# A change to a kernel

A Trainium2 kernel in raw Bass. Each change is traced through the code before it is run; then its result is given, and at the end why.

## The inputs

From the reference program:

~~~python
kernel_name = 'mk_flamingo_gated_d1_seqx_r4_2f8323'
~~~

The reference program's inputs, by name, type and shape:

~~~text
x: float32 [16, 128, 1024]
ctx_4096: float32 [16, 128, 1024]
g_xattn: float32 [1]
g_ffn: float32 [1]
L0_xattn_Wq: float32 [1024, 1024]
L0_xattn_bq: float32 [1024]
L0_xattn_Wk: float32 [1024, 1024]
L0_xattn_bk: float32 [1024]
L0_ffn_A_w: float32 [512, 1024]
L0_ffn_B_w: float32 [1024, 512]
L0_ffn_Wq_w: float32 [16, 1024]
L0_ffn_keys: float32 [64, 16]
~~~

## The kernel

This version passes the check below. Parts that the changes do not touch are left out, as marked.

~~~python
import concourse.bass as bass
from concourse import mybir
from contextlib import ExitStack
class SelfSync:
    def __init__(self, eng, sem):
        self.eng, self.sem, self.n = eng, sem, 0
    def done(self, ins):
        self.n += 1
        ins.then_inc(self.sem, 1)
        self.eng.wait_ge(self.sem, self.n)
def gated_xattn_moe(nc, x, x_t, ctx, ctx_t, smalls, ident_d, wq_d, wk_d, a_t, b_t, router_w, keys_t, out):
    f32, f32r, i32 = mybir.dt.float32, mybir.dt.float32r, mybir.dt.int32
    ALU, ACT, AX = mybir.AluOpType, mybir.ActivationFunctionType, mybir.AxisListType
    P = 128
    T, D = x.shape
    KD = D // P
    NT = T // P
    H2 = D // 2
    Q4 = H2 // P
    NPR = T // D
    NS = 7 * NPR
    NPAIR = NT // 2
# ... lines 23 to 33 left out
    P1, P7, P2, P6, P5, P4, P3 = range(7)
# ... lines 35 to 40 left out
    with ctx_mgr:
        def sem(name):
            return ctx_mgr.enter_context(nc.semaphore(name))
        def sems(name, n):
            return [sem(f"{name}{i}") for i in range(n)]
        ctx_mgr.enter_context(nc.sbuf_tensor("arena", [P, 53200], f32))
        def at(name, kb, shape, dt=f32):
            return nc.alloc_sbuf_tensor_at(name, shape, dt, offset=BASE + int(kb * 1024))
# ... lines 49 to 70 left out
        A_AT = {P1: 64, P7: 96, P2: 80, P6: 16, P5: 0, P4: 32, P3: 48}
# ... lines 72 to 76 left out
        a1, a2, a3, a4 = (at(f"a{i + 1}", 160 + 8 * i, [P, Q4, H2]) for i in range(4))
        cbuf = at("cbuf", 196, [P, D])
        ct = at("ct", 196, [NT, P])
        xbuf = at("xbuf", 200, [P, D])
        cfree = [at(f"cfree{i}", 64 + 4 * i, [P, D]) for i in range(4)]
        C_OF_SLOT = {1: (0,), 2: (1,), 3: (2,), 4: (3,), 5: (4,), 6: (5,), 7: (6,), 8: (7, 8, 9), 9: (10, 11, 12, 13),
                     10: (14, 15)}
        def c_rows(t):
            return cfree[(t - 7) % 4] if 7 <= t < 15 else cbuf
        def c_turn(t):
            return (1 + (t - 7) % 4, (t - 7) // 4 + 1) if 7 <= t < 15 else (0, min(t, 7) + 1)
        XEARLY = 6
        xearly = [at(f"xearly{i}", (64, 68, 112, 116, 120, 124)[i], [P, D]) for i in range(XEARLY)]
        def x_rows(t):
            return xearly[t] if t < XEARLY else xbuf
        BT_AT = (16, 24, 0, 8, 32, 40, 48)
        bt = [at(f"bt{m}", BT_AT[m], [P, 2, 2, H2], f32r) for m in range(7)]
        bt_raw = [at(f"bt_raw{m}", BT_AT[m] + 4, [P, 2, H2]) for m in range(7)]
        o_u2 = at("o_u2", 56, [P, H2])
        o_p1 = at("o_p1", 58, [P, H2])
        o_e = at("o_e", 60, [P, H2])
        o_y = at("o_y", 126, [P, H2])
        sc = at("sc", 62, [P, 4, NE])
        gate = at("gate", 63, [P, 2, NE])
        art = at("art", 64, [P, 2, KD, 2, ZC], f32r)
        art_raw = at("art_raw", 82, [P, KD, 2, ZC])
        xnt = [at(f"xnt{i}", (100, 192)[i], [P, 2, KD, P], f32r) for i in range(2)]
        xt0 = at("xt0", 100, [P, KD, 2 * P])
# ... lines 105 to 110 stand in the diff
        b12 = at("b12", 136, [P, 2, 2, H2], f32r)
        b12_raw = at("b12_raw", 140, [P, 2, H2])
        ZA11, ZA12, ZA22, ZS3, ZS1, ZS2, ZS4 = range(7)
        Z_OF = {P1: ZA11, P7: ZS3, P2: ZA12, P6: ZS2, P5: ZS1, P4: ZA22, P3: ZS4}
        gb = at("gb", 128, [P, KD, 2 * P])
        xt1 = at("xt1", 136, [P, KD, 2 * P])
        cn = [at(f"cn{i}", 144 + 8 * i, [P, 2, D], f32r) for i in range(2)]
        cn_raw = [at(f"cn_raw{i}", 148 + 8 * i, [P, D]) for i in range(2)]
        cn0 = at("cn0", 100, [P, 2, D], f32r)
        cn0_raw = at("cn0_raw", 104, [P, D])
        xs = [at(f"xs{i}", 160 + 8 * i, [P, 2, D]) for i in range(3)]
        zg = at("zg", 184, [P, 2, NB])
        zr = at("zr", 188, [P, 2, KB, P])
        logits = at("logits", 200, [P, 2, P])
        probs = at("probs", 201, [P, 2, P])
        pt = at("pt", 202, [P, 2, 2, P], f32r)
        ident = little("ident", [P, P])
        ones = little("ones", [P, P])
        kt = little("kt", [RD, NE])
        c_bc = little("c_bc", [P, 2, P])
        small = little("small", [P, 2 * KD + 2])
        bq_c, bk_c = small[:, 0:KD], small[:, KD:2 * KD]
        tanh_g = little("tanh_g", [P, 2])
        neg_mean_w = little("neg_mean_w", [P, KD])
        row_sum_w = little("row_sum_w", [P, KD, 2])
# ... lines 136 to 155 left out
        neg_top = little("neg_top", [P, 1])
        gate_sum = little("gate_sum", [P, 3])
        ps = ctx_mgr.enter_context(nc.psum_tensor("ps", [P, 8, 512], f32))
        const_in, ident_in, rk_in, ones_set, tanh_done = (
            sem(n) for n in ("const_in", "ident_in", "rk_in", "ones_set", "tanh_done"))
        wq_in = [[sem(f"wq_in{i}{h}") for h in range(2)] for i in range(2)]
        wk_in = sems("wk_in", 4)
        sum_done, mean_done, wq_hi, wq_lo = (sem(n) for n in ("sum_done", "mean_done", "wq_hi", "wq_lo"))
        wk_hi, wk_lo, wk_used, u_acc, v_acc = (sem(n) for n in ("wk_hi", "wk_lo", "wk_used", "u_acc", "v_acc"))
        mt_done, mt_raw = sem("mt_done"), sem("mt_raw")
        uv_ready, uv_done, uv_set = sem("uv_ready"), sem("uv_done"), sem("uv_set")
        v_hi, v_lo = sem("v_hi"), sem("v_lo")
        btc_in, btc_set, btc_st = sem("btc_in"), sem("btc_set"), sem("btc_st")
        s_raw = sem("s_raw")
        l_hi, l_lo = sem("l_hi"), sem("l_lo")
        b_in = sems("b_in", 4)
        t3_set, t2_set, t1_set, t4_set = (sem(n) for n in ("t3_set", "t2_set", "t1_set", "t4_set"))
        ring_hi, ring_lo, ck_done, sl_done = (sem(n) for n in ("ring_hi", "ring_lo", "ck_done", "sl_done"))
        p1_set, e_set, c11_set, u2_set, u3_set, c22_set, u4_set, c21_set, c12_set = (
            sem(n) for n in ("p1_set", "e_set", "c11_set", "u2_set", "u3_set", "c22_set", "u4_set", "c21_set", "c12_set"))
        c11_st, c22_st, c21_st, c12_st = (sem(n) for n in ("c11_st", "c22_st", "c21_st", "c12_st"))
        c_in, xe_in = sems("c_in", 5), sems("xe_in", XEARLY)
        x_in, c_done, x_done, x1s_sum, x1s_mean = (
            sem(n) for n in ("x_in", "c_done", "x_done", "x1s_sum", "x1s_mean"))
        gb_in, xt_in = sem("gb_in"), sems("xt_in", 2)
# ... lines 181 to 186 stand in the diff
            sem(n) for n in ("sc_done", "cb_set", "max_done", "exp_done", "pt_done", "pt_hi", "pt_lo"))
        cn_hi, cn_lo, att_done, x1_set, mean_set, sq_done, ln_set, xn_set = (
            sem(n) for n in ("cn_hi", "cn_lo", "att_done", "x1_set", "mean_set", "sq_done", "ln_set", "xn_set"))
        xnt_done, xnt_hi, xnt_lo, z_done, top_done, e_done, zg_set = (
            sem(n) for n in ("xnt_done", "xnt_hi", "xnt_lo", "z_done", "top_done", "e_done", "zg_set"))
        zt_done, zr_set, zc_raw, zc_hi, zc_lo = (
            sem(n) for n in ("zt_done", "zr_set", "zc_raw", "zc_hi", "zc_lo"))
        o_done, op1_set, oe_set, oy_set, ou2_set, ou3_set, v11_set, v21_set, v12_set = (
            sem(n) for n in ("o_done", "op1_set", "oe_set", "oy_set", "ou2_set", "ou3_set", "v11_set", "v21_set",
                             "v12_set"))
        o11_set, o22_set, o21_set, o12_set = (sem(n) for n in ("o11_set", "o22_set", "o21_set", "o12_set"))
        o11_st, o22_st, o21_st, o12_st = (sem(n) for n in ("o11_st", "o22_st", "o21_st", "o12_st"))
        b12_in, ze_hi, ze_lo = sem("b12_in"), sem("ze_hi"), sem("ze_lo")
        dve_self, pool_self = sem("dve_self"), sem("pool_self")
        block = ctx_mgr.enter_context(nc.Block())
        def f(ap):
            return ap.bitcast(f32)
        def wait_wk_used(eng, n):
            half, k = divmod(n, KD)
            if k == KD - 1:
                eng.wait_ge(mt_done, 8 * (half + 1))
            else:
                eng.wait_ge(wk_used, n - half + 1)
        def wait_chunk_used(eng, s, k):
            if k == Q4 - 1:
                eng.wait_ge(sl_done, Q4 * (s + 1))
            else:
                eng.wait_ge(ck_done, (Q4 - 1) * s + k + 1)
        def right_raw(s):
            return {P1: bq[B11], P7: a3, P2: bq[B21], P6: a3, P5: bq[B12], P4: bq[B21], P3: bq[B22]}[s % 7]
        def wait_right(eng, s, k):
            pr, m = divmod(s, 7)
            if m in (P1, P2, P3):
                eng.wait_ge(b_in[{P1: B11, P2: B21, P3: B22}[m]], 16 * (pr + 1))
            else:
                eng.wait_ge({P7: t3_set, P6: t2_set, P5: t1_set, P4: t4_set}[m], 2 * pr + k // 2 + 1)
# ... lines 223 to 247 left out
        def o_banks(m, p=0):
            return {P1: 7, P7: 5, P2: 6, P6: 0, P5: 1, P4: 6, P3: 7}[m]
        @block.sync
        def _(sp):
# ... lines 252 to 312 left out
            def load_xs(p, i):
                t = 2 * p + i
                sp.dma_start(x_of(p, i), x[t * P:(t + 1) * P, :]).then_inc(xs_in[i], 16)
            def load_cb(p):
                sp.wait_ge(max_done, p)
                sp.dma_start(c_bc[:].rearrange("p i t -> p (i t)"),
                             c_d[2 * p:2 * p + 2, :].rearrange("i t -> (i t)").unsqueeze(0).to_broadcast([P, 2 * P]))\
                    .then_inc(cb_in, 16)
            def load_bt(m):
                row = {P1: (0, 0), P7: (2, 1), P2: (2, 0), P6: (0, 0), P5: (0, 1), P4: (2, 0), P3: (2, 1)}[m]
                n, h = row
                if m in (P1, P2, P3):
                    src = b_t[n * P:(n + 2) * P, h * H2:(h + 1) * H2].rearrange("(k p) n -> p k n", p=P)
                else:
                    src = bts_d[:, n:n + 2, h * H2:(h + 1) * H2]
                sp.dma_start(bt_raw[m][:], src).then_inc(bt_in[m], 16)
            sp.wait_ge(uv_done, 1)
            load_c(0)
            for s in range(NS):
# ... lines 332 to 335 left out
                if s == 8:
                    sp.wait_ge(c_done, 7)
                    load_c(15)
                    sp.wait_ge(sl_done, Q4 * 8)
# ... lines 340 to 345 left out
                if m == P6:
                    if pr + 1 < NPR:
# ... lines 348 to 351 left out
                if m == P5 and pr + 1 < NPR:
                    sp.wait_ge(ring_lo, 4 * (7 * pr + P5) + 4)
                    load_b(pr + 1, B12)
                if m == P4:
                    sp.wait_ge(ring_lo, 4 * (7 * pr + P4) + 4)
                    if pr + 1 < NPR:
                        load_b(pr + 1, B21)
                    else:
                        load_cn(0, 0)
                        load_bt(P1)
                        load_bt(P7)
                        sp.wait_ge(sl_done, Q4 * 12)
                        load_bt(P2)
                        load_bt(P6)
                    sp.wait_ge(c22_set, 4 * (pr + 1))
                    store_c(pr, 3, a2).then_inc(c22_st, 16)
                if m == P3:
                    if pr + 1 < NPR:
                        sp.wait_ge(ring_lo, 4 * (7 * pr + P3) + 4)
# ... lines 371 to 373 left out
                if m == P1 and pr > 0:
                    sp.wait_ge(c12_set, 4 * pr)
                    store_c(pr - 1, 1, a4).then_inc(c12_st, 16)
                if s == 9:
                    sp.wait_ge(sl_done, Q4 * 9)
                    load_xt(0)
                    sp.dma_start(rw[:], router_w).then_inc(rk_in, 16)
                    sp.wait_ge(t1_set, 2 * NPR)
                    sp.wait_ge(c11_st, 16)
                    sp.wait_ge(c21_st, 16)
                    load_gb(0)
                if s == 10:
                    sp.wait_ge(sl_done, Q4 * 10)
                    for h in range(2):
                        sp.dma_start(art_raw[:, :, h, 0:NB // 2],
                                     a_t[:, h * NB // 2:(h + 1) * NB // 2].rearrange("(k p) n -> p k n", p=P))\
                            .then_inc(art_in, 16)
                    sp.wait_ge(ring_lo, 4 * (7 + P5) + 4)
                    load_xt(1)
                if s == 11:
                    sp.wait_ge(c11_st, 32)
                    load_xs(0, 0)
                    load_xs(0, 1)
                    sp.wait_ge(sc_done, 1)
                    load_cn(0, 1)
                    load_gb(1)
# ... lines 400 to 417 stand in the diff
            load_bt(P3)
            def store_o(p, i, h, ready, done):
                t = 2 * p + i
                sp.wait_ge(ready, p + 1)
                sp.dma_start(out[t * P:(t + 1) * P, h * H2:(h + 1) * H2], x_of(p, i, h)).then_inc(done, 16)
            for p in range(NPAIR):
                if p == 1:
                    sp.wait_ge(c21_st, 32)
                    load_xs(2, 0)
                    load_xs(2, 1)
                if p >= 2 and p + 1 < NPAIR:
                    sp.wait_ge(o11_st, 16 * (p - 1))
                    sp.wait_ge(o12_st, 16 * (p - 1))
                    load_xs(p + 1, 0)
                    sp.wait_ge(o22_st, 16 * (p - 1))
                    sp.wait_ge(o21_st, 16 * (p - 1))
                    load_xs(p + 1, 1)
                if p + 2 < NPAIR:
                    sp.wait_ge(sc_done, p + 2)
                    load_xt(p + 2)
                    if p == 0:
                        sp.wait_ge(c12_st, 16 * NPR)
                    load_gb(p + 2)
                    load_cb(p + 2)
                    for i in range(2):
# ... lines 443 to 468 left out
        def _(pool):
            own = SelfSync(pool, pool_self)
            def tt(out_, a, b, op):
                return nc.gpsimd.tensor_tensor(out_, a, b, op)
# ... lines 473 to 486 left out
            def add_u3(pr, b):
# ... lines 488 to 492 left out
                tt(a3[:, b, :], a4[:, b, :], a2[:, b, :], ALU.add).then_inc(u3_set, 1)
# ... lines 494 to 498 left out
            for k in range(Q4):
                split_left(4, P5, k, lraw[P5])
            for k in range(Q4):
                split_left(5, P4, k, lraw[P4])
            for b in range(Q4):
                add_u3(0, b)
            for k in range(Q4):
                split_left(6, P3, k, lraw[P3])
            def split_cn(p, i):
                pool.wait_ge(cn_hi, cn_order(p, i))
                c, raw = att_cn(p, i), att_cn_raw(p, i)
                for h in range(2):
                    cols = slice(h * H2, (h + 1) * H2)
                    tt(c[:, 1, cols], raw[:, cols], f(c[:, 0, cols]), ALU.subtract).then_inc(cn_lo, 1)
# ... lines 513 to 518 left out
            split_cn(0, 1)
            split_cn(0, 0)
            def split_bt(m):
                pool.wait_ge(bt_hi, m + 1)
                for k in range(2):
                    tt(bt[m][:, 1, k, :], bt_raw[m][:, k, :], f(bt[m][:, 0, k, :]), ALU.subtract).then_inc(bt_lo, 1)
            pool.wait_ge(ring_lo, 4 * NS)
            split_bt(P1)
            split_bt(P7)
            split_bt(P2)
            split_bt(P6)
            split_cn(1, 1)
            split_cn(1, 0)
            split_bt(P5)
            split_bt(P4)
            split_bt(P3)
            for p in range(NPAIR):
# ... lines 536 to 574 left out
                if p + 2 < NPAIR:
                    split_cn(p + 2, 0)
                    split_cn(p + 2, 1)
# ... lines 578 to 581 left out
        def _(act):
            def copy(out_, in_, sem_):
                nc.scalar.activation(out_, in_, ACT.Copy).then_inc(sem_, 1)
            act.dma_start(small[:], smalls).then_inc(const_in, 16)
            def split_wk(n):
# ... lines 587 to 589 left out
                copy(wk[:, n % 3, 0, :], wk_raw[:, n % 4, :], wk_hi)
# ... lines 591 to 610 left out
            def take_m(p, b):
                act.wait_ge(mt_done, 8 * p + b + 1)
                to = ((q11, q21), (lraw[P2], lraw[P4]))[p][b // 4]
                copy(to[:, b % 4, :], ps[:, b, :], mt_raw)
# ... lines 615 to 618 left out
            def split_left(m, k, raw):
                copy(lhs[m][:, 0, k, :], raw[:, k, :], l_hi)
            def split_right(s, k):
# ... lines 622 to 624 left out
                copy(ring[:, k, 0, :], right_raw(s)[:, k, :], ring_hi)
# ... lines 626 to 660 left out
            copy(ones_r[:], ones[:], v_hi)
            copy(v_split[:, 0, :], v_bc[:], v_hi)
            def take_p1(pr):
# ... lines 664 to 667 left out
                for b in range(Q4):
                    act.wait_ge(sl_done, Q4 * (7 * pr + P1) + b + 1)
                    copy(a4[:, b, :], ps[:, (7 * pr + P1) % 2 * 4 + b, :], p1_set)
            def take_e(pr):
                if pr == 0:
                    act.wait_ge(s_raw, 2)
                else:
                    act.wait_ge(c22_st, 16 * pr)
                for b in range(Q4):
                    act.wait_ge(sl_done, Q4 * (7 * pr + P7) + b + 1)
                    copy(a2[:, b, :], ps[:, (7 * pr + P7) % 2 * 4 + b, :], e_set)
            def split_cn(p, i):
                act.wait_ge(cn_in[i], 16 * (p + 1))
                copy(att_cn(p, i)[:, 0, :], att_cn_raw(p, i)[:], cn_hi)
# ... lines 682 to 685 left out
            def exp(p):
                act.wait_ge(max_done, p + 1)
                for i in range(2):
                    nc.scalar.activation(probs[:, i, :], logits[:, i, :], ACT.Exp, bias=neg_max[:, i:i + 1],
                                         scale=SCALE, accum_out=row_sum[:, i:i + 1]).then_inc(exp_done, 1)
            def split_pt(p):
                act.wait_ge(pt_done, p + 1)
                copy(pt[:, 0, :, :].rearrange("p i t -> p (i t)"), ps[:, score_bank(p), 0:2 * P], pt_hi)
# ... lines 694 to 711 left out
            def split_xnt(p, i):
                for h in range(2):
                    act.wait_ge(xnt_done, 4 * p + 2 * i + h + 1)
                    copy(xnt[i][:, 0, 4 * h:4 * h + 4, :].rearrange("p k t -> p (k t)"), ps[:, xt_bank(p, i) + h, :], xnt_hi)
# ... lines 716 to 718 left out
            def split_art(ks):
                for k in ks:
                    copy(art[:, 0, k, :, 0:NB // 2], art_raw[:, k, :, 0:NB // 2], ar_hi)
            for s in range(NS):
# ... lines 723 to 741 left out
                if s == 12:
                    split_cn(0, 1)
                if s == 0:
                    act.wait_ge(uv_done, 1)
                    copy(uk[:], ps[:, 4, 0:KD + 1], uv_set)
                    act.wait_ge(uv_done, 2)
                    copy(v_bc[:].rearrange("p (h n) -> p h n", h=2), ps[:, 5:7, :], uv_set)
# ... lines 749 to 757 left out
                if s == 2:
                    for k in range(Q4):
                        split_left(P5, k, lraw[P5])
                if s == 3:
                    for k in range(Q4):
                        split_left(P4, k, lraw[P4])
                if s == 4:
                    act.wait_ge(s_raw, 4)
                    for k in range(Q4):
                        split_left(P3, k, lraw[P3])
                if s == 12:
                    split_cn(0, 0)
                if s == 11:
                    take_cb()
                    act.wait_ge(ct_done, 1)
                    nc.scalar.activation(ct[:], ps[0:NT, 1, 0:P], ACT.Identity, bias=uk[0:NT, KD:KD + 1])\
                        .then_inc(ct_set, 1)
                    split_right(12, 2)
                    act.wait_ge(r_done, 1)
                    copy(art[:, 0, :, :, NB // 2:ZC], ps[:, 0, :].rearrange("p (k c e) -> p k c e", k=KD, c=2), r_hi)
                    split_art(range(4, 5))
                    exp(0)
                if s + 1 < NS and s != 11:
                    split_right(s + 1, 2)
                if s < NT - XEARLY:
                    load_x(XEARLY + s)
                if s == 11:
                    split_pt(0)
                    split_art(range(5, KD))
            def split_bt(m):
                act.wait_ge(bt_in[m], 16)
                copy(bt[m][:, 0, :, :], bt_raw[m][:], bt_hi)
            for m in (P1, P7, P2, P6):
# ... lines 791 to 812 stand in the diff
                        act.wait_ge(zt_done, 2 * (NPAIR - 1) + i + 1)
                        copy(z_end[:, i, 0].rearrange("p k t -> p (k t)"), ps[:, zt_bank(NPAIR - 1, i), :], ze_hi)
                    break
                if p >= 1:
                    q = p - 1
                    take_zr(q, 0)
                    act.wait_ge(zr_set, 2 * q + 1)
                    if q >= 1:
                        act.wait_ge(o_done, o_count(q - 1, P2))
                    copy(zs[:, ZA11:ZA12 + 1, 0].rearrange("p m k t -> p m (k t)"),
                         zr[:, 0].rearrange("p (m k) t -> p m (k t)", m=2), zc_hi)
                    take_zr(q, 1)
                    act.wait_ge(zr_set, 2 * q + 2)
                    if q >= 1:
                        act.wait_ge(o_done, 7 * q)
                    copy(zs[:, ZA22, 0], zr[:, 1, 2:4], zc_hi)
                if p >= 1:
                    act.wait_ge(zc_raw, 2 * q + 1)
# ... lines 831 to 836 stand in the diff
                         zs_raw[:, ZS1:ZS4 + 1, 1].rearrange("p m k t -> p m (k t)"), zc_hi)
                if p + 1 < NPAIR:
                    square(p + 1, 0)
                    square(p + 1, 1)
                if p == NPAIR - 1:
                    exp_top(p, 0)
                    exp_top(p, 1)
                if p >= 1:
                    act.wait_ge(o_done, o_count(q, P1))
                    if q >= 1:
                        act.wait_ge(ou2_set, q)
                        act.wait_ge(v11_set, q)
                    copy(o_p1[:], ps[:, o_banks(P1, q), :], op1_set)
                if p < NPAIR - 1:
                    exp_top(p, 0)
                if p + 1 < NPAIR:
                    normalize(p + 1, 0)
                if p + 1 == NPAIR - 1:
                    normalize(p + 1, 1)
                if p == 0:
                    split_bt(P3)
                if p >= 1:
                    act.wait_ge(o_done, o_count(q, P7))
                    if q >= 1:
                        act.wait_ge(o22_set, q)
                    copy(o_e[:], ps[:, o_banks(P7, q), :], oe_set)
                if p < NPAIR - 1:
                    exp_top(p, 1)
                if 1 <= p < NPAIR - 2:
                    split_cn(p + 2, 0)
                if 1 <= p < NPAIR - 1:
                    act.wait_ge(o_done, o_count(q, P5))
                    if q >= 1:
                        act.wait_ge(o22_set, q)
                    copy(o_y[:], ps[:, o_banks(P5, q), :], oy_set)
                if p + 1 < NPAIR:
                    split_xnt(p + 1, 0)
                if p + 1 < NPAIR - 1:
                    normalize(p + 1, 1)
                if p == 0:
                    split_cn(p + 2, 0)
                if 1 <= p < NPAIR - 2:
                    split_cn(p + 2, 1)
                if p == NPAIR - 2:
                    act.wait_ge(b12_in, 16)
                    copy(b12[:, 0, :, :], b12_raw[:], bt_hi)
                if p + 1 < NPAIR:
                    split_xnt(p + 1, 1)
                if p == 0:
                    split_cn(p + 2, 1)
        @block.vector
        def _(dve):
            own = SelfSync(dve, dve_self)
            def tt(out_, a, b, op):
                return nc.vector.tensor_tensor(out_, a, b, op)
# ... lines 892 to 991 left out
            def bank(pr, m, b):
                return ps[:, (7 * pr + m) % 2 * 4 + b, :]
            def take_c11(pr, b):
# ... lines 995 to 1000 left out
                dve.wait_ge(p1_set, Q4 * pr + b + 1)
                dve.wait_ge(sl_done, Q4 * (7 * pr + P2) + b + 1)
                nc.vector.scalar_tensor_tensor(a1[:, b, :], bank(pr, P2, b), uk[:, b:b + 1], a4[:, b, :],
                                               ALU.add, ALU.add).then_inc(c11_set, 1)
            def take_u2(pr, b):
                if b == 0:
                    dve.wait_ge(c11_set, Q4 * pr + Q4)
                dve.wait_ge(sl_done, Q4 * (7 * pr + P6) + b + 1)
                tt(a4[:, b, :], bank(pr, P6, b), a4[:, b, :], ALU.add).then_inc(u2_set, 1)
            def take_c22(pr, b):
                dve.wait_ge(u3_set, Q4 * pr + b + 1)
                dve.wait_ge(sl_done, Q4 * (7 * pr + P5) + b + 1)
                nc.vector.scalar_tensor_tensor(a2[:, b, :], bank(pr, P5, b), uk[:, 4 + b:5 + b], a3[:, b, :],
                                               ALU.add, ALU.add).then_inc(c22_set, 1)
            def take_u4(pr, b):
                if b == 0:
                    dve.wait_ge(u2_set, Q4 * pr + Q4)
                nc.vector.scalar_tensor_tensor(a4[:, b, :], bank(pr, P5, b), uk[:, b:b + 1], a4[:, b, :],
                                               ALU.add, ALU.add).then_inc(u4_set, 1)
            def take_c21(pr, b):
                if b == 0:
                    dve.wait_ge(c22_set, Q4 * pr + Q4)
                dve.wait_ge(sl_done, Q4 * (7 * pr + P4) + b + 1)
                nc.vector.scalar_tensor_tensor(a3[:, b, :], bank(pr, P4, b), uk[:, 4 + b:5 + b], a3[:, b, :],
                                               ALU.add, ALU.add).then_inc(c21_set, 1)
            def take_c12(pr, b):
# ... lines 1027 to 1033 stand in the diff
                                               accum_out=c_cols[:, t:t + 1]).then_inc(c_done, 1)
            def softmax_head(p):
                if p == 0:
                    dve.wait_ge(cb_set, 1)
                else:
                    dve.wait_ge(sc_done, p + 1)
                    dve.wait_ge(cb_in, 16 * p)
                    dve.wait_ge(exp_done, 2 * p)
                for i in range(2):
                    last = nc.vector.scalar_tensor_tensor(
                        logits[:, i, :], ps[:, score_bank(p), i * P:(i + 1) * P],
                        rs1[:, 2 * p + i:2 * p + i + 1], c_bc[:, i, :], ALU.mult, ALU.add)
                own.done(last)
                row_max = ps[:, score_bank(p), 3 * P:3 * P + 2]
                own.done(nc.vector.tensor_reduce(row_max, logits[:], AX.X, ALU.max))
                nc.vector.tensor_scalar(neg_max[:], row_max, -SCALE, None, ALU.mult).then_inc(max_done, 1)
            def split_pt(p):
                dve.wait_ge(pt_hi, p + 1)
                tt(pt[:, 1, :, :].rearrange("p i t -> p (i t)"), ps[:, score_bank(p), 0:2 * P],
                   f(pt[:, 0, :, :]).rearrange("p i t -> p (i t)"), ALU.subtract).then_inc(pt_lo, 1)
                dve.wait_ge(exp_done, 2 * p + 2)
                own.done(nc.vector.reciprocal(att_scale[:, 0, :], row_sum[:]))
                own.done(nc.vector.tensor_scalar(att_scale[:, 1, :], att_scale[:, 0, :], tanh_g[:, 0:1], None, ALU.mult))
            def add_attended(p, i):
                dve.wait_ge(att_done, 2 * p + i + 1)
                dve.wait_ge(xs_in[i], 16 * (p + 1))
# ... lines 1060 to 1074 left out
            def split_xnt(p, i):
                for h in range(2):
                    dve.wait_ge(xnt_hi, 4 * p + 2 * i + h + 1)
                    tt(xnt[i][:, 1, 4 * h:4 * h + 4, :].rearrange("p k t -> p (k t)"), ps[:, xt_bank(p, i) + h, :],
                       f(xnt[i][:, 0, 4 * h:4 * h + 4, :]).rearrange("p k t -> p (k t)"), ALU.subtract)\
                        .then_inc(xnt_lo, 1)
# ... lines 1081 to 1090 left out
            def gate_z(p, i):
# ... lines 1092 to 1101 left out
                elif i == 0:
                    dve.wait_ge(c12_st, 16 * NPR)
                nc.vector.tensor_tensor(
# ... lines 1105 to 1107 left out
                    ALU.mult).then_inc(zg_set, 1)
# ... lines 1109 to 1119 left out
            def take_o21(p):
                dve.wait_ge(o_done, o_count(p, P4))
                dve.wait_ge(v21_set, p + 1)
                tt(x_of(p, 1, 0), ps[:, o_banks(P4, p), :], x_of(p, 1, 0), ALU.add).then_inc(o21_set, 1)
            def take_o12(p):
                dve.wait_ge(o_done, o_count(p, P3))
                dve.wait_ge(v12_set, 2 * p + 2)
                tt(x_of(p, 0, 1), ps[:, o_banks(P3, p), :], x_of(p, 0, 1), ALU.add).then_inc(o12_set, 1)
            for s in range(NS):
# ... lines 1129 to 1131 left out
                if m == P5:
                    for b in range(Q4):
                        take_u2(pr, b)
                if m == P4:
# ... lines 1136 to 1141 left out
                if m == P3:
# ... lines 1143 to 1148 left out
                if s == 0:
# ... lines 1150 to 1152 left out
                    tt(lraw[P5][:], lraw[P4][:], q21[:], ALU.add).then_inc(s_raw, 1)
                if s + 1 < NS:
                    split_right(s + 1, 0)
                if s == 11:
                    dve.wait_ge(x_done, NT)
                    dve.wait_ge(u2_set, Q4 * NPR)
# ... lines 1159 to 1165 left out
                if s == 0:
                    dve.wait_ge(s_raw, 2)
                    tt(lraw[P6][:], lraw[P5][:], q11[:], ALU.subtract).then_inc(s_raw, 1)
# ... lines 1169 to 1174 left out
                if s == 0:
                    dve.wait_ge(s_raw, 3)
                    dve.wait_ge(l_hi, 12)
                    tt(lraw[P3][:], lraw[P2][:], lraw[P6][:], ALU.subtract).then_inc(s_raw, 1)
# ... lines 1179 to 1196 left out
            for b in range(Q4):
                take_c12(NPR - 1, b)
            split_xnt(0, 0)
            def add_p1(q):
                dve.wait_ge(op1_set, q + 1)
                row = x_of(q, 0).rearrange("p (h n) -> p h n", h=2)
                tt(row, row, o_p1[:].unsqueeze(1).to_broadcast([P, 2, H2]), ALU.add).then_inc(v11_set, 1)
            def add_p7(q):
                dve.wait_ge(oe_set, q + 1)
                own.done(tt(o_e[:], o_e[:], o_p1[:], ALU.add))
                row = x_of(q, 1).rearrange("p (h n) -> p h n", h=2)
                tt(row, row, o_e[:].unsqueeze(1).to_broadcast([P, 2, H2]), ALU.add).then_inc(v21_set, 1)
            def add_p6(q):
                dve.wait_ge(o_done, o_count(q, P6))
                dve.wait_ge(v11_set, q + 1)
                dve.wait_ge(v21_set, q + 1)
                to = xs[q % 3][:].rearrange("p i (h n) -> p (i h) n", h=2)[:, 1:4, :]
                tt(to, ps[:, o_banks(P6, q), :].unsqueeze(1).to_broadcast([P, 3, H2]), to, ALU.add)\
                    .then_inc(ou2_set, 1)
            def add_p5(q):
                dve.wait_ge(o_done, o_count(q, P5))
                dve.wait_ge(ou2_set, q + 1)
                to = xs[q % 3][:, :, H2:D]
                tt(to, ps[:, o_banks(P5, q), :].unsqueeze(1).to_broadcast([P, 2, H2]), to, ALU.add)\
                    .then_inc(o22_set, 1)
            def add_p4(q):
                dve.wait_ge(o_done, o_count(q, P4))
                dve.wait_ge(ou2_set, q + 1)
                tt(x_of(q, 1, 0), ps[:, o_banks(P4, q), :], x_of(q, 1, 0), ALU.add).then_inc(o21_set, 1)
            def add_p3(q):
# ... lines 1227 to 1237 stand in the diff
                top_scores(p, 0)
# ... lines 1239 to 1244 stand in the diff
                if p >= 1:
# ... lines 1246 to 1253 stand in the diff
            def split_z_end(i):
                dve.wait_ge(ze_hi, i + 1)
                tt(z_end[:, i, 1].rearrange("p k t -> p (k t)"), ps[:, zt_bank(p, i), :],
                   f(z_end[:, i, 0]).rearrange("p k t -> p (k t)"), ALU.subtract).then_inc(ze_lo, 1)
            split_xnt(p, 1)
            for i in range(2):
                top_scores(p, i)
                gate_z(p, i)
            add_p1(q)
            take_o11(q)
            split_z_end(0)
            add_p7(q)
            split_z_end(1)
            add_p6(q)
            add_p5(q)
            add_p4(q)
            add_p3(q)
            for n, (i, h, done) in enumerate(((0, 0, o11_set), (0, 1, o12_set), (1, 0, o21_set))):
                dve.wait_ge(o_done, 7 * p + n + 1)
                tt(x_of(p, i, h), ps[:, end_bank(i, h), :], x_of(p, i, h), ALU.add).then_inc(done, 1)
            for e in range(2):
                dve.wait_ge(o_done, 7 * p + 4 + e)
                cols = slice(e * H2 // 2, (e + 1) * H2 // 2)
                to = x_of(p, 1, 1)[:, cols]
                tt(to, ps[:, end_bank(1, 1, e), cols], to, ALU.add).then_inc(o22_set, 1)
        @block.tensor
        def _(pe):
# ... lines 1281 to 1309 left out
            def wait_bank(s, b):
# ... lines 1311 to 1315 left out
                else:
# ... lines 1317 to 1323 left out
                    pe.wait_ge((p1_set, e_set, c11_set, u2_set, u4_set, c21_set, c12_set)[m], Q4 * pr + b + 1)
            def slot_chunk(s, k):
# ... lines 1326 to 1329 left out
                for b in range(Q4):
# ... lines 1331 to 1334 left out
                                                ring[:, k, c, :], start=(k == 0 and q == 0),
                                                stop=(k == Q4 - 1 and q == 2))
                    if k == Q4 - 1:
                        last.then_inc(sl_done, 1)
                if k < Q4 - 1:
                    last.then_inc(ck_done, 1)
            def biases():
                pe.wait_ge(uv_ready, 1)
                for b in range(4):
                    pe.wait_ge(mt_raw, 12 + b + 1)
                for i in range(KD):
                    nc.tensor.matmul(ps[:, 4, i:i + 1], acc_u[:, i * P:(i + 1) * P], ones[:, 0:1],
                                     start=True, stop=True)
                nc.tensor.matmul(ps[:, 4, KD:KD + 1], ones[:], kb_part[:], start=True, stop=True).then_inc(uv_done, 1)
            def bias_rows():
                pe.wait_ge(v_lo, 1)
                for h in range(2):
                    for c in range(2):
                        last = nc.tensor.matmul(ps[:, 5 + h, :], ones_r[:], v_split[:, c, h * H2:(h + 1) * H2],
                                                start=(c == 0), stop=(c == 1))
                last.then_inc(uv_done, 1)
            def scores(p, part=range(2)):
                b = score_bank(p)
                pe.wait_ge(gb_in, 16 * (p + 1))
                pe.wait_ge(xt_in[p > 0], 16 * max(p, 1))
                if p == 0:
# ... lines 1361 to 1367 stand in the diff
                for i in part:
                    cols = slice(i * P, (i + 1) * P)
                    for k in range(KD):
                        last = nc.tensor.matmul(ps[:, b, cols], xt[:, k, cols], gb[:, k, cols],
                                                start=(k == 0), stop=(k == KD - 1))
                if part[-1] == 0:
                    return
                if p == 0:
                    pe.wait_ge(c_done, 2)
                    for i in range(2):
                        last = nc.tensor.transpose(ps[:, b, (2 + i) * P:(3 + i) * P],
                                                   c_cols[:, i:i + 1].to_broadcast([P, P]), ident[:])
                last.then_inc(sc_done, 1)
            def transpose_probs(p):
                pe.wait_ge(exp_done, 2 * p + 2)
                for i in range(2):
                    last = nc.tensor.transpose(ps[:, score_bank(p), i * P:(i + 1) * P], probs[:, i, :], ident[:])
                last.then_inc(pt_done, 1)
            def attend(p, i):
                pe.wait_ge(pt_lo, p + 1)
                pe.wait_ge(cn_lo, 2 * cn_order(p, i))
                b, c_t = att_bank(p, i), att_cn(p, i)
                for h in range(2):
                    for q, (a, c) in enumerate(HILO):
                        last = nc.tensor.matmul(ps[:, b + h, :], pt[:, a, i, :], c_t[:, c, h * H2:(h + 1) * H2],
                                                start=(q == 0), stop=(q == 2))
# ... lines 1394 to 1402 left out
            def experts_in(p, i, part=range(48)):
                for n in part:
                    half, q, kk, h = n // 24, n // 8 % 3, n // 2 % 4, n % 2
                    if n == 0:
                        pe.wait_ge(xnt_lo, 4 * p + 2 * i + 2)
                    k = 4 * half + kk
                    a, c = HILO[q]
                    last = nc.tensor.matmul(ps[:, 2 * i + h, 0:ZC], xnt[i][:, a, k, :], art[:, c, k, h, :],
                                            start=(n < 2), stop=(n >= 46))
                if part[-1] == 47:
                    last.then_inc(z_done, 1)
            def transpose_z(p, i):
                pe.wait_ge(zg_set, 2 * p + i + 1)
# ... lines 1416 to 1419 left out
            def out_product(p, m):
                if p == 0:
                    pe.wait_ge(bt_lo, 2 * m + 2)
                pe.wait_ge(zc_lo, 4 * p + {P1: 1, P7: 3, P2: 1, P6: 4, P5: 4, P4: 2, P3: 4}[m])
# ... lines 1424 to 1435 left out
            for s in range(1, NS):
                for k in range(Q4):
                    slot_chunk(s, k)
                    if s == 11 and k == 1:
                        scores(0)
                        pe.wait_ge(c_done, NT)
                        nc.tensor.transpose(ps[0:NT, 1, 0:P], c_cols[:], ident[:]).then_inc(ct_done, 1)
                        pe.wait_ge(rk_in, 32)
                        for c in range(KD):
                            last = nc.tensor.matmul(ps[:, 0, c * NE:(c + 1) * NE], rw[:, c * P:(c + 1) * P], kt[:],
                                                    start=True, stop=True)
                        last.then_inc(r_done, 1)
                    if s == 11 and k == 3:
                        transpose_probs(0)
                    if s == 13 and k == 1:
                        pe.wait_ge(c21_set, Q4 * NPR - 2)
                        attend(0, 0)
                        pe.wait_ge(c21_set, Q4 * NPR)
                        attend(0, 1)
            pe.wait_ge(x1_set, 2)
            scores(1, range(1))
            transpose_xn(0, 0)
            scores(1, range(1, 2))
            transpose_xn(0, 1)
            for p in range(NPAIR - 1):
                q = p - 1
# ... lines 1462 to 1480 stand in the diff
                    out_product(q, P1)
                pe.wait_ge(x1_set, 2 * (p + 1) + 1)
                experts_in(p, 1)
                if p >= 1:
                    pe.wait_ge(x1_set, 2 * (p + 1) + 2)
                    out_product(q, P7)
                    out_product(q, P2)
                    pe.wait_ge(zg_set, 2 * p + 1)
                    out_product(q, P6)
                    out_product(q, P5)
                    pe.wait_ge(o11_set, q + 1)
                    out_product(q, P4)
                    pe.wait_ge(op1_set, q + 1)
                    out_product(q, P3)
                if p == 0:
                    scores(2, range(1))
                    pe.wait_ge(zg_set, 1)
                    transpose_xn(1, 0)
                    scores(2, range(1, 2))
                    transpose_xn(1, 1)
                else:
                    pe.wait_ge(ou2_set, q + 1)
                    pe.wait_ge(oy_set, q + 1)
                    transpose_xn(p + 1, 0)
                    if p + 2 < NPAIR:
                        scores(p + 2)
                        pe.wait_ge(zg_set, 2 * p + 2)
# ... lines 1508 to 1517 left out
            experts_in(p, 0)
            experts_in(p, 1)
# ... lines 1520 to 1528 left out
            out_product(q, P5)
            pe.wait_ge(o11_set, q + 1)
            out_product(q, P4)
            pe.wait_ge(op1_set, q + 1)
            out_product(q, P3)
            pe.wait_ge(bt_lo, 16)
            right = ((bt[P1], b12), (bt[P2], bt[P3]))
# ... lines 1536 to 1551 left out
def kernel(x, ctx_4096, g_xattn, g_ffn, L0_xattn_Wq, L0_xattn_bq, L0_xattn_Wk, L0_xattn_bk,
# ... lines 1553 to 1556 left out
    B, S, D = x.shape
# ... lines 1558 to 1576 left out
~~~

## The check

Each version is built for the chip and then run in the instruction-level simulator with its race detector on. The run must end, and the outputs must be finite and agree with the reference within bounds. A version can fail by a data race, a semaphore race, a deadlock, NaN or inf, wrong values, a read of memory that it has not written, or a refusal by the build. The simulator fills memory that was never written with NaN and refuses most reads of bytes that still belong to an earlier tile.

## Change 1, to the kernel above

~~~diff
--- before.py
+++ after.py
@@ -105,6 +105,7 @@
         xn = at("xn", 108, [P, D])
         xn_last = at("xn_last", 128, [P, D])
         rw = at("rw", 108, [RD, D])
+        c12_part = at("c12_part", 92, [P, H2])
         zs = at("zs", 112, [P, 7, 2, 2, P], f32r)
         zs_raw = at("zs_raw", 112, [P, 7, 2, 2, P])
         z_end = at("z_end", 128, [P, 2, 2, KB, P], f32r)
@@ -181,6 +182,7 @@
         cn_in, xs_in = sems("cn_in", 2), sems("xs_in", 2)
         art_in, r_done, r_hi, r_lo, ar_hi, ar_lo = (
             sem(n) for n in ("art_in", "r_done", "r_hi", "r_lo", "ar_hi", "ar_lo"))
+        c12_out = sem("c12_out")
         ct_done, ct_set, spill_st, cb_in = (sem(n) for n in ("ct_done", "ct_set", "spill_st", "cb_in"))
         bt_in, bt_hi, bt_lo = sems("bt_in", 7), sem("bt_hi"), sem("bt_lo")
         sc_done, cb_set, max_done, exp_done, pt_done, pt_hi, pt_lo = (
@@ -400,18 +402,18 @@
                 if s == 13:
                     sp.wait_ge(ct_set, 1)
                     sp.dma_start(c_d, ct[:]).then_inc(spill_st, 16)
-                    sp.wait_ge(sl_done, Q4 * 13)
-                    load_bt(P5)
-                    load_bt(P4)
-                    sp.wait_ge(spill_st, 16)
-                    load_cb(1)
-                    sp.wait_ge(c22_st, 32)
-                    load_xs(1, 0)
-                    load_xs(1, 1)
                     sp.wait_ge(ring_lo, 4 * NS)
                     load_cn(1, 1)
             sp.wait_ge(att_done, 1)
             load_cn(1, 0)
+            sp.wait_ge(spill_st, 16)
+            load_cb(1)
+            sp.wait_ge(c22_st, 32)
+            load_xs(1, 0)
+            load_xs(1, 1)
+            sp.wait_ge(sl_done, Q4 * 13)
+            load_bt(P5)
+            load_bt(P4)
             sp.wait_ge(c12_set, 4 * NPR)
             store_c(NPR - 1, 1, a4).then_inc(c12_st, 16)
             sp.wait_ge(sl_done, Q4 * NS)
@@ -791,22 +793,23 @@
                 split_bt(m)
             square(0, 0)
             square(0, 1)
+            act.wait_ge(sl_done, Q4 * (7 * (NPR - 1) + P3) + 1)
+            copy(c12_part[:], ps[:, 4, :], c12_out)
             normalize(0, 0)
-            split_bt(P5)
+            split_cn(1, 1)
             split_xnt(0, 0)
             normalize(0, 1)
-            split_bt(P4)
-            split_cn(1, 1)
+            split_cn(1, 0)
+            exp(1)
             act.wait_ge(spill_st, 16)
             split_xnt(0, 1)
-            split_cn(1, 0)
             def take_zr(p, i):
                 act.wait_ge(zt_done, 2 * p + i + 1)
                 if i == 0 and p >= 1:
                     act.wait_ge(zc_lo, 4 * p)
                 copy(zr[:, i, :, :].rearrange("p k t -> p (k t)"), ps[:, zt_bank(p, i), :], zr_set)
             for p in range(NPAIR + 1):
-                if p + 1 < NPAIR:
+                if 1 <= p < NPAIR - 1:
                     exp(p + 1)
                 if p == NPAIR:
                     for i in range(2):
@@ -831,6 +834,9 @@
                     copy(zs[:, ZS3, 0], zs_raw[:, ZS3, 1], zc_hi)
                 if p + 1 < NPAIR:
                     split_pt(p + 1)
+                if p == 0:
+                    split_bt(P5)
+                    split_bt(P4)
                 if p >= 1:
                     act.wait_ge(zc_raw, 2 * q + 2)
                     copy(zs[:, ZS1:ZS4 + 1, 0].rearrange("p m k t -> p m (k t)"),
@@ -1027,7 +1033,11 @@
                 if b == 0:
                     dve.wait_ge(u4_set, Q4 * pr + Q4)
                 dve.wait_ge(sl_done, Q4 * (7 * pr + P3) + b + 1)
-                tt(a4[:, b, :], bank(pr, P3, b), a4[:, b, :], ALU.add).then_inc(c12_set, 1)
+                if pr == NPR - 1 and b == 0:
+                    dve.wait_ge(c12_out, 1)
+                    tt(a4[:, b, :], c12_part[:], a4[:, b, :], ALU.add).then_inc(c12_set, 1)
+                else:
+                    tt(a4[:, b, :], bank(pr, P3, b), a4[:, b, :], ALU.add).then_inc(c12_set, 1)
             def c_column(t):
                 dve.wait_ge(c_in[c_turn(t)[0]], 16 * c_turn(t)[1])
                 nc.vector.scalar_tensor_tensor(c_rows(t)[:], c_rows(t)[:], 1.0, v_bc[:], ALU.mult, ALU.mult,
@@ -1227,11 +1237,9 @@
                 dve.wait_ge(o_done, o_count(q, P3))
                 dve.wait_ge(o22_set, q + 1)
                 tt(x_of(q, 0, 1), ps[:, o_banks(P3, q), :], x_of(q, 0, 1), ALU.add).then_inc(o12_set, 1)
-            split_xnt(0, 1)
             for p in range(NPAIR - 1):
                 softmax_head(p + 1)
-                if p >= 1:
-                    split_xnt(p, 1)
+                split_xnt(p, 1)
                 split_pt(p + 1)
                 add_attended(p + 1, 0)
                 add_attended(p + 1, 1)
@@ -1239,6 +1247,8 @@
                 norm2(p + 1)
                 gate_z(p, 0)
                 top_scores(p, 1)
+                if p == 0:
+                    split_xnt(1, 0)
                 gate_z(p, 1)
                 if p >= 1:
                     take_o11(p - 1)
@@ -1246,8 +1256,8 @@
                     take_ou2(p - 1)
                 if p >= 1:
                     take_o21(p - 1)
-                split_xnt(p + 1, 0)
                 if p >= 1:
+                    split_xnt(p + 1, 0)
                     take_o12(p - 1)
             p = NPAIR - 1
             q = p - 1
@@ -1361,7 +1371,7 @@
                     pe.wait_ge(ident_in, 16)
                     pe.wait_ge(u2_set, Q4 * NPR)
                 elif p == 1:
-                    pe.wait_ge(c12_set, Q4 * (NPR - 1) + 1)
+                    pe.wait_ge(c12_out, 1)
                 else:
                     pe.wait_ge(pt_lo, p)
                 xt = xt0 if p == 0 else xt1
@@ -1462,19 +1472,21 @@
                 if p == 0:
                     pe.wait_ge(ar_lo, KD)
                     pe.wait_ge(r_lo, 1)
-                experts_in(p, 0, range(0, 8))
+                experts_in(p, 0, range(0, 12))
                 if p == 1:
                     transpose_z(0, 0)
                     transpose_z(0, 1)
-                experts_in(p, 0, range(8, 32))
+                experts_in(p, 0, range(12, 32))
                 transpose_probs(p + 1)
-                experts_in(p, 0, range(32, 48))
+                experts_in(p, 0, range(32, 44 if p == 0 else 48))
                 if p >= 1:
                     pe.wait_ge(zr_set, 2 * q + 2)
                 attend(p + 1, 0)
                 if p == 0:
                     pe.wait_ge(c12_set, Q4 * NPR)
                 attend(p + 1, 1)
+                if p == 0:
+                    experts_in(p, 0, range(44, 48))
                 if p >= 1:
                     if p >= 2:
                         pe.wait_ge(o12_set, q)
~~~

### Trace

1. Hunks in order.
- `c12_part` at 92 KiB, [128, 512] f32, so 92 to 94 KiB.
- New semaphore `c12_out`.
- sync queue: the loads of bt[P5], bt[P4], cb(1) and xs(1, *) move from s == 13 to after `load_cn(1, 0)`.
- scalar queue: copy of PSUM bank 4 to `c12_part`; split_cn(1,1) and split_cn(1,0) move earlier ahead of the pair loop, and `exp(1)` moves before it; split_bt(P5), split_bt(P4) move into p == 0 after split_pt(1).
- `take_c12` reads `c12_part` for the last round, b = 0.
- vector: split_xnt(0,1) goes behind softmax_head(1); split_xnt(1,0) sits between top_scores(0,1) and gate_z(0,1).
- PE: scores(1) waits on `c12_out`; experts_in(0,0) is cut at 12, 32, 44, 48.

2. Sizes: KD = D/128, H2 = D/2, Q4 = H2/128. Four banks of 512 columns and `out` halves give H2 = 512, D = 1024, KD = 8, Q4 = 4. T/D = NPR, and the code uses s up to 13, `c11_st` 32 and `c22_st` 32, so NPR = 2, NS = 14, NT = 16, NPAIR = 8.

3. Bytes of `c12_part`: 92 to 94. Which printed buffers cover it? A_AT[P2] = 80 to 96 (if a left operand is 16 KiB: [P,2,Q4,H2] is 16 KiB), so P2's left split covers 80 to 96. cfree 64 to 80. art: [P,2,8,2,ZC]; `art_raw` begins at 82 and `art` at 64, so art is at most 18 KiB (ZC = 144) and art_raw [P,8,2,144] is 9 KiB: 82 to 91. xnt[0] and xt0 begin at 100. P7's left is 96 to 112. So 92 to 94 is inside lhs[P2] only, among printed buffers. ZC check: NB/2 + NE/2-like tail; NB = KB*128 = 512 with zg 184 to 188 being [P,2,512]; NB/2 = 256 then? art [P,2,8,2,ZC] with ZC > 256 would be 32 KiB+ and reach 64 + 2*8*2*ZC*4 = 64 + 128*ZC bytes.

4. That corrects step 3. zg [P,2,NB] at 184 and zr at 188: zr is [P,2,KB,128]; `ps[:, zt_bank, :]` of 512 columns fills KB*128, so KB = 4. zr is 4 KiB, 188 to 192. NB can be at most 512. art of ZC columns takes 128*ZC bytes. The split copy `ps[:, 0, :].rearrange("p (k c e)", k=KD, c=2)` has e = 512/16 = 32, so ZC = NB/2 + 32, and NE = 64. The out_product uses a K of D-like halves; NB = 512 gives KB = 4 and ZC = 288. Then art is 36,864 bytes = 36 KiB: 64 to 100, ending exactly where xnt[0] starts at 100. art_raw is [P,8,2,288]*4 = 18 KiB: 82 to 100, exactly the c = 1 half of art.

5. So 92 to 94 lies inside art's second plane, art[:, 1], which is 82 to 100. Row k of that plane is 2*288*4 = 2,304 bytes. Offset of 92 from 82 is 10,240 bytes, so k = 4 starts at 9,216 (91 KiB), k = 5 at 11,520. 92 to 94 is plane bytes 10,240 to 12,288: the second half of k = 4 (bytes 10,240 to 11,520) and the first 768 bytes of k = 5. Within k = 4, h = 0 spans 9,216 to 10,368 and h = 1 spans 10,368 to 11,520.
Does the scalar copy therefore overwrite the low part of the router/down weights?

6. Who writes and reads these bytes? `art_raw` is loaded at s == 10. Scalar's `split_art` reads art_raw and writes art[:, 0]; another engine (a left-out region, `ar_lo`) computes art[:, 1] = art_raw - f(art[:, 0]) in place. PE waits `ar_lo` >= KD and `r_lo` >= 1 before experts_in(0, 0), whose n with c = 1 reads `art[:, c, k, h, :]` for all k and h. It reads 288 columns of each of k = 4 and k = 5, for every p from 0 to 7.
The scalar copy waits `sl_done >= 4*(7 + 6) + 1 = 53`. P3 is index 6, s = 13. Scalar's queue has already run split_art(5..7) at s == 11, so `ar_lo` for these rows may come before or after; either way nothing reloads art.

7. The alternative must be tested: is NB really 512? `load` takes a_t[:, h*NB/2 : ...] as two DMAs of [P, KD, NB/2]. zg is [P, 2, NB] at 184, zr at 188: NB of 512 fits exactly 4 KiB. zr's evacuation `copy(zr[:, i].rearrange("p k t -> p (k t)"), ps[:, zt_bank, :])` takes the full bank of 512, so KB*128 = 512. `zs_raw`'s two-row pieces and zr[:, 1, 2:4] give KB = 4. KB counts 128-wide blocks of the z row, and `zg` transposes to `zr`; b_t rows (n..n+2)*128 with n = 0 or 2 are 4*128 = 512 rows. Hence NB = KB*128 = 512 is fixed unless a left-out line defines it otherwise. The accumulator `ps[:, 2*i+h, 0:ZC]` with ZC = 288 fits a bank; two halves of 256 give z's 512, plus 2*32 = 64 scores. `sc` [P,4,64] is 1 KiB at 62, gate at 63 [P,2,64] half a KiB, art at 64. All consistent.

8. Does anything rewrite art rows 4 and 5 after the copy? The low subtraction of k = 4, 5: scalar's `split_art(range(4, 5))` and `range(5, KD)` run at s == 11. The lo split's engine and place are left out (vector lines 1159 to 1196 or pool 513 to 518). If it came after the copy it would compute from a damaged art_raw; if before, the copy destroys finished values. `r_lo` writes only columns 256 to 287 of each row: for k = 4, h = 0 that is plane bytes 9,216+1,024 = 10,240 to 10,368, the first 128 bytes of `c12_part`. The two addresses 64 and 82 for `art` and `art_raw` also confirm ZC apart from NB: the 18 KiB between them is 8*2*ZC*4, so ZC = 288.

9. Is the overwrite ordered, or does it race? If the low split is on the gpsimd queue in lines 513 to 518, before the printed `split_cn(0, 1)`, then `cn_lo` gates attend(0, ·) at s == 13, k == 1, which precedes `sl_done` 53. If it is on vector before the last `split_right`, `ring_lo` gates slot 13 likewise. Its exact place is left out. The later PE read is ordered: experts_in(0, 0) waits `xnt_lo`, whose chain starts with scalar's split_xnt(0, 0), queued after the copy. So the printed chains favour an ordered overwrite and a stale-weight read rather than an unordered pair.

10. The PSUM side of the copy. Round 1, P3: (7 + 6) % 2 * 4 + 0 = bank 4, matching `ps[:, 4, :]`, and `sl_done` 53 covers it. PE's scores(1) waits `c12_out` before reusing a bank, and vector's b = 0 waits `c12_out` and reads SBUF. Vector's new operand is SBUF + SBUF in fp32, both at partition 0, which is legal. This part closes.

11. Deadlock check. Scalar `exp(1)` needs `max_done` 2 from softmax_head(1), which needs `sc_done` 2 and `cb_in` 16. PE runs scores(1) around transpose_xn(0, 0) and (0, 1); normalize(0, 0) and (0, 1) precede exp(1) on scalar. Vector puts softmax_head(1) before split_xnt(0, 1), and scalar's split_xnt(0, 1) follows exp(1). No cycle there.
Vector's split_xnt(1, 0) before gate_z(0, 1) needs transpose_xn(1, 0), which waits `zg_set` 1 from gate_z(0, 0), already issued. No cycle.
On gpsimd, split_cn(1, ·) precedes split_bt(P5), which needs `bt_hi` 5; scalar supplies it after split_pt(1), which needs only transpose_probs(1) after experts n < 32. That closes.

12. PE accumulation: parts 0–12, 12–32, 32–44 and 44–48 cover 48 once, with start at n < 2 and stop at n >= 46. The interposed attend uses `att_bank`, which is left out. Columns of banks 0 and 1 hold open groups meanwhile, as at the older cuts.

13. Weighing. The decisive fault is `c12_part` at 92, inside art[:, 1, 4:6]. A bank of context-score partial products replaces low-order weight residues, so both z and the router scores of every pair take finite, large errors. The values are finite, so no NaN arises from it. The certain effect is a wrong result; a race report against the unseen low split is possible and ranks second. The forecast is wrong values.

Verdict before the run: it gives wrong values (chance of passing: 6 in 100).

### Result

The version read memory that it had not written, or went out of bounds.

~~~text
RuntimeError: Attempt to read data for sbuf tensor art_117 (id: 75) accessed memory that's potentially conflicting with
  - c12_part_125 (line 48, 
~~~

## Trying a fix

Steps 3 to 6 found it: `c12_part` at 92 (92 to 94 KiB) lies inside `art` (64 to 100 KiB), which PE still reads. The message names `art_117` read over `c12_part_125`. The simulator refuses that read instead of letting wrong values through. A repair needs 2 KiB dead at `sl_done` 53, such as 56.

~~~diff
--- before.py
+++ after.py
@@ -106,5 +106,5 @@
         xn_last = at("xn_last", 128, [P, D])
         rw = at("rw", 108, [RD, D])
-        c12_part = at("c12_part", 92, [P, H2])
+        c12_part = at("c12_part", 56, [P, H2])
         zs = at("zs", 112, [P, 7, 2, 2, P], f32r)
         zs_raw = at("zs_raw", 112, [P, 7, 2, 2, P])
~~~

The left operand of P3 likely spans 48 to 64 KiB, so 56 to 58 is its low plane's row k = 0. `sl_done` 53 comes in chunk k = 3, after every read of that row. `bt[P3]` ends at 56, and `o_u2`, which shares the bytes, belongs to the later output phase. `art` stays whole. The risks are an unseen user of 56 to 58 and a second fault among the moved waits, chiefly banks shared by `attend` and the open expert sums. Chance of passing: 77 in 100.

The patched version failed with a data race.

~~~text
PsumBankConflict: PSUM bank conflict (core 0): DVE READ(ps) and the earlier PE WRITE(ps) both use PSUM bank 2, partitions 0-31, and nothing orders them: the earlier instruction is PE instruction #1312 and engine DVE is only synchronized with PE instructions through #1282. Two engines may not access one 2048-byte PSUM bank within the same 32-partition quadrant at the same time, reads included and whether or not their bytes overlap (here partitions 0-127 on PE and 0-127 on DVE): the bank is one single-ported RAM per partition and the hardware does not arbitrate. On trn2 the NEFF runs to completion and NRT reports TRAINIUM_NC_ERROR_TYPE_PSUM_COLLISION (NRT_EXEC_COMPLETED_WITH_ERR, code 1004), a colliding read can return corrupted data and a colliding Activation or DVE write is mostly dropped; measured for every pairing of a PE write, an Activation read or write and a DVE read or write in one block, clean across quadrants and across banks. Order the two with a semaphore wait, or put them on different banks. (neuron-cc's scheduler fences such pairs, in a pass concourse does not run; Tile 
~~~

### A second try, on top of the first

The first fault is gone; one it hid shows. PE #1312 writes bank 2, and DVE, which reads bank 2, knows PE only to #1282. Change 1 put `split_xnt(1, 0)` ahead of `gate_z(0, 1)`. The wait `xnt_lo` 6 of `experts_in(1, 0)` therefore no longer covers that gate's read of banks 2 and 3. If #1282 ends `transpose_xn(1, 0)`, then 8 score matmuls, 8 transposes and 12 expert matmuls reach #1310, so #1312 is likely in `transpose_z(0, 0)`. That call asks only `zg_set` 1. The wait `zr_set` before `attend` suggests that `attend` takes over its bank. PE must wait `zg_set` 2; before `transpose_xn(1, 1)` this covers every later write, as the branch for p >= 1 does.

~~~diff
--- before.py
+++ after.py
@@ -1510,4 +1510,5 @@
                     transpose_xn(1, 0)
                     scores(2, range(1, 2))
+                    pe.wait_ge(zg_set, 2)
                     transpose_xn(1, 1)
                 else:
~~~

`zg_set` 2 comes from `gate_z(0, 1)`, the last reader of the expert sums in banks 2 and 3. That gate stands behind `split_xnt(1, 0)` on vector, which needs only `transpose_xn(1, 0)`, already issued, and scalar has `exp_top(0, 1)` ahead of its own split. No cycle follows. The moved split on vector stays. What remains is the guess at the left-out bank numbers and a third fault further on. Chance of passing: 84 in 100.

The patched version passed the check.

The run confirms that offset 56 and the added wait together pass; the patched version was not run on a chip. Offset 56 rests on guessed left-out lines; so does naming `transpose_z`. `zg_set` 2 also holds back `transpose_xn(1, 1)`; a wait just before `transpose_z(0, 0)` would likely do. "as the branch for p >= 1 does": the printed wait there runs for p = 1 to 5, and the lines after it are left out. "needs only": `split_xnt(1, 0)` also waits for scalar's `xnt_hi`.

## Why change 1 failed

Placing two tensors over the same bytes is safe only while the shared bytes are not read through the older one after the newer one is written, unless they are first written again; the check refuses most such reads. Before the change, `take_c12` read the bank itself, and nothing printed wrote over `art` once its halves were made. A chip would be harmed as well (not run): by the code, the bytes that hold the low parts of those weights are overwritten with the first P3 bank of slot 13.

The second fault follows the Trainium skill's PSUM page: two engines' accesses to one bank and quadrant need an order between them, reads included. A wait on a count does not cover what the signalling engine does after it raised that count. Until the change, vector finished `gate_z(0, 1)` before it split the next pair's rows, so the count that lets the next experts start also vouched for the gate.

The trace in hindsight. Steps 4 to 6 found the overlap and the stale reader. Step 13 chose the wrong class: "The values are finite, so no NaN arises from it. The certain effect is a wrong result". It assumed the run would reach the comparison, though the check, as printed, "refuses most reads of bytes that still belong to an earlier tile".

Step 3 wrongly placed the bytes "inside lhs[P2] only" and bounded `art` at 18 KiB; steps 4 and 5 correct both. Step 13's possible race against the low split is not shown by any run.

Step 11 looked at the moved `split_xnt(1, 0)` for a cycle alone: "No cycle." holds, but the move also took away an order, and the first try's run, with the overlap gone, reported a bank conflict. The patched version passes with an explicit wait in its place.

To carry over. When a change adds a tensor at a fixed offset, list every tensor over those bytes through which they are still read later; if they are read under the old name with no rewrite, this simulator refuses most such reads before any values are compared. When it moves a signalling instruction earlier, list what that signal used to vouch for, and see that whatever still needs the order gets it from another wait.
